# A change to a kernel

A Trainium2 kernel in Tile. Each change is traced through the code before it is run; then its result is given, and at the end why.

## The inputs

From the reference program:

~~~python
kernel_name = 'mk_seq_postln_d1_jaxref_r4_fd8ac3'
~~~

The reference program's inputs, by name, type and shape:

~~~text
L0_attn_hidden_states: float32 [2, 2048, 512]
L0_attn_Wq: float32 [512, 1024]
L0_attn_Wk: float32 [512, 1024]
L0_attn_Wv: float32 [512, 2048]
L0_attn_Wg: float32 [512, 2048]
L0_attn_Ws: float32 [512, 1024]
L0_attn_Wo: float32 [2048, 512]
L0_attn_g_norm_weight: float32 [128]
L0_ffn_W1: float32 [2048, 512]
L0_ffn_W2: float32 [512, 2048]
L0_ffn_W3: float32 [2048, 512]
~~~

## The kernel

This version passes the check below. Parts that the changes do not touch are left out, as marked.

~~~python
from contextlib import ExitStack
from itertools import chain
import concourse.bass as bass
import concourse.tile as tile
from concourse import mybir
from concourse.masks import make_identity, make_upper_triangular
from concourse._compat import with_exitstack
F32 = mybir.dt.float32
AF = mybir.ActivationFunctionType
ALU = mybir.AluOpType
AX = mybir.AxisListType
PSUM = bass.MemoryType.PSUM
P = 128
D = 512
KC = D // P
H = 16
DK = 64
DV = 128
M = 64
HG = 4
NG = H // HG
NQ = 4
TH = P // 2
HALVES = (slice(0, TH), slice(TH, P))
FF = 2048
NFB = FF // P
NPB = NFB // 2
NSET = NFB // 4
HD = D // 2
TQ = 2 * P
EPS = 1e-5
CLAMP = 32.0
# ... lines 33 to 49 left out
):
    nc = tc.nc
    B, T, _ = x.shape
    NCB = T // P
    NCH = B * NCB
    of = out.rearrange("b t d -> (b t) d")
    NBLK = NCB // 4
    const = ctx.enter_context(tc.tile_pool(name="const", bufs=1))
    small = ctx.enter_context(tc.tile_pool(name="small", bufs=4))
    ident = const.tile([P, P], F32, name="ident")
    make_identity(nc, ident)
    causal3 = const.tile([P, P + TH], F32, name="causal")
    causal = causal3[:, 0:P]
    make_upper_triangular(nc, causal, val=1.0, diag=True)
    nc.gpsimd.tensor_copy(causal3[:, P:], causal3[:, 0:TH])
    mhalf = const.tile([P, 2 * NQ], F32, name="mhalf")
    nc.gpsimd.memset(mhalf, -0.5)
    gn = const.tile([P, 1], F32, name="gn")
    nc.sync.dma_start(out=gn, in_=gnw.rearrange("(p o) -> p o", o=1))
    within = const.tile([P, TH], F32, name="within")
    for h in HALVES:
        nc.gpsimd.tensor_copy(within[h], causal[h, h])
    within_b = within.rearrange("p (o q t) -> p o q t", o=1, q=1).to_broadcast([P, 2, NQ, TH])
    def row_stats(src):
        st = small.tile([P, 6], F32, name="st")
        nc.vector.bn_stats(st, src)
        mv = small.tile([P, 2], F32, name="mv")
        nc.vector.bn_aggr(mv, st)
        rs = small.tile([P, 1], F32, name="lrs")
        nc.gpsimd.tensor_scalar(rs, mv[:, 1:2], 1.0, EPS, ALU.mult, ALU.add)
        nc.gpsimd.tensor_tensor(rs, rs, mhalf[:, 0:1], ALU.pow)
        return mv[:, 0:1], rs
    def normalize(t, stats):
        nc.vector.tensor_scalar(t, t, *stats, ALU.subtract, ALU.mult)
    LEFT = {1: 0, 2: 1, 3: 6, 4: 2, 5: 3, 6: 4, 7: 5}
    RIGHT = {1: 0, 2: 1, 3: 2, 4: 6, 5: 3, 6: 4, 7: 5}
    SUM = {1: "c1", 6: "c1", 7: "c1", 4: "c1", 5: "c2", 3: "c2", 2: "c3"}
    dram = ctx.enter_context(tc.tile_pool(name="dram", bufs=1, space=bass.MemoryType.DRAM))
    w2s = [dram.tile([P, 7, HD], F32, name=f"w2s{hb}") for hb in range(NPB)]
    w13s = [dram.tile([P, 7, 7, 2, P], F32, name=f"w13s{p}") for p in range(NSET)]
    fxd = [dram.tile([P, 7, 7, 2 * P], F32, name=f"fxd{j}") for j in range(NBLK)]
    yb = {(j, r, b): dram.tile([P, 2, 2, 2 * P], F32, name=f"yb{j}{r}{b}") for j in range(NBLK - 1) for r in range(2) for b in range(2)}
    yl = dram.tile([P, 7, 2, 2, 2 * P], F32, name="yl")
    yd = [dram.tile([P, D], F32, name=f"yd{n}") for n in range(NCH)]
    wp = ctx.enter_context(tc.tile_pool(name="wp", bufs=1))
    xp = ctx.enter_context(tc.tile_pool(name="xp", bufs=2))
    hp = ctx.enter_context(tc.tile_pool(name="hp", bufs=1))
    pch = ctx.enter_context(tc.tile_pool(name="pch", bufs=1, space=PSUM))
    NU = NBLK * NSET
    OUTER = (1, 2, 5, 3, 6, 7, 4)
    DELAY = 9
    FILL = {("q", 1): 0, ("q", 5): 1, ("q", 2): 1, ("q", 6): 1, ("q", 7): 2, ("q", 3): 1, ("q", 4): 1}
    FILL |= {("v", 1): 0, ("v", 6): 1, ("v", 5): 1, ("v", 2): 1, ("v", 7): 1, ("v", 3): 1, ("v", 4): 1}
    FIRST = sum(FILL.values())
    INNER = (1, 5, 6, 2, 7, 3, 4)
    BLOCK = {1: 0, 2: 0, 5: 3, 7: 3, 6: 1, 3: 1, 4: 2}
    ENDS = (2, 7, 3, 4)
    def sums(pool, width, name):
        return {c: pool.tile([P, width], F32, name=name + c, tag=c, bufs=2 if c == "c1" else 1) for c in ("c1", "c2", "c3")}
    xb, acc, res, h, wt = {}, {}, {}, {}, []
    def open_x(name, outer, width):
        t = wp.tile([P, 7, 2, width], F32, name=name).rearrange("p a b c -> p (a b c)")
        for i, m in enumerate(outer):
            xb[RIGHT[m]] = t[:, i * 7 * TQ : (i + 1) * 7 * TQ].rearrange("p (k t) -> p k t", t=TQ)
            load_x(0, RIGHT[m])
    def open_acc(names, **where):
        t = where.pop("pool", hp).tile([P, len(names), 4, 2 * TQ], F32, name="acc" + names, bufs=1, **where)
        for i, n in enumerate(names):
            acc[n] = t[:, i]
    def load_x(blk, at):
        nc.sync.dma_start(out=xb[at], in_=fxd[blk][:, at])
    def load_w(u, i):
        t = xp.tile([P, 7, 2, P], F32, name="xb")
        nc.sync.dma_start(out=t, in_=w13s[u % NSET][:, LEFT[OUTER[i]]])
        return t
    later = []
    def after(slots, f):
        later.append([slots, f])
    def slot():
        for e in later:
            e[0] -= 1
        for e in [e for e in later if e[0] <= 0]:
            later.remove(e)
            e[1]()
    def silu(h, at, src):
        if at == 11:
            h["hid"] = fp.tile([P, 2, 7, 2 * TQ], F32, name="hid")
            h["a21"] = fp.tile([P, 2, 2 * TQ], F32, name="a21", bufs=1)
# ... lines 138 to 144 left out
        def piece(i):
            nc.gpsimd.tensor_tensor(o[:, i], o[:, i], lin[:, i], ALU.mult)
            if at == 12:
                nc.gpsimd.tensor_tensor(hid[:, i, 5], hid[:, i, 0], a21[:, i], ALU.subtract)
            elif at == 22:
                nc.gpsimd.tensor_tensor(hid[:, i, 3], a21[:, i], hid[:, i, 2], ALU.add)
                nc.gpsimd.tensor_tensor(hid[:, i, 4], hid[:, i, 3], hid[:, i, 0], ALU.subtract)
            elif at == 21:
                nc.gpsimd.tensor_tensor(hid[:, i, 6], hid[:, i, 1], hid[:, i, 4], ALU.subtract)
        for i in range(2):
            after(2 + i, lambda i=i: piece(i))
    def up(u, h):
# ... lines 157 to 159 left out
        def add(into, s, b, first=None):
            nc.vector.tensor_tensor(into[:, b], s, (into if first is None else first)[:, b], ALU.add)
        for i, m in enumerate(OUTER):
# ... lines 163 to 170 left out
            if i == 3:
                h["w2"] = w2p.tile([P, 2, 7, HD], F32, name="w2t")
                for j in range(2):
                    nc.sync.dma_start(out=h["w2"][:, j], in_=w2s[p + j * NSET])
            c = sums(pch, 2 * TQ, "")
            for k in INNER:
                s = c[SUM[k]]
# ... lines 178 to 200 left out
    def down(u, h):
        blk, p = divmod(u, NSET)
        for k in range(4):
            if p == 0:
                if blk == 0:
                    t = hp.tile([P, 2, D], F32, name="res", tag="h3", bufs=4)
# ... lines 207 to 225 left out
                def finish(rows=rows, stats=stats):
                    for (t, n), st in zip(rows, stats):
                        normalize(t, st)
                        nc.sync.dma_start(out=of[n * P : (n + 1) * P, :], in_=t)
                after(12, finish)
    def last_block():
        j = NBLK - 1
        n = KC * 2 * TQ
        room = fp.tile([P, 2, 7, 2 * TQ], F32, name="room", tag="hid").rearrange("p a b c -> p (a b c)")
# ... lines 235 to 240 left out
        rows = w2p.tile([P, 2, 7, HD], F32, name="rows", tag="w2t").rearrange("p a b c -> p (a b c)")
        todo = [(b, k) for k in range(2) for b in range(2)]
        rows = [rows[:, i * D : (i + 1) * D] for i in range(4)]
# ... lines 244 to 246 left out
        for i, (b, k) in enumerate(todo):
            tp = pdn.tile([P, KC, P], F32, name="tpy", tag=("c2", "c3")[i % 2])
# ... lines 249 to 261 left out
        for m in range(7):
            t = ip.tile([P, 2, 2, TQ], F32, name="inner")
# ... lines 264 to 274 left out
    with ExitStack() as att:
        keep = att.enter_context(tc.tile_pool(name="keep", bufs=1))
        c2 = att.enter_context(tc.tile_pool(name="c2", bufs=2))
        c1 = att.enter_context(tc.tile_pool(name="c1", bufs=1))
        yp = att.enter_context(tc.tile_pool(name="yp", bufs=8))
        wpo = att.enter_context(tc.tile_pool(name="wpo", bufs=1))
        pps = att.enter_context(tc.tile_pool(name="pps", bufs=1, space=PSUM))
        ps = [pps.tile([P, 2, 512], F32, name=f"ps{i}") for i in range(2)]
        def bank(at, width=P):
            return ps[at // 2][:, at % 2].rearrange("p (i t) -> p i t", t=width)
        def banks(at, width=P):
            return ps[at // 2].rearrange("p b (i t) -> p b i t", t=width)
        def flat(at):
            return ps[at // 2].rearrange("p b (i t) -> p (b i) t", t=P)
        within_scores = [ps[1 - k].rearrange("p j (k i t) -> p k j i t", k=2, t=TH)[:, 0] for k in range(2)]
        pn = ps[1].rearrange("p j (k i m) -> p k j i m", k=2, m=M)[:, 0]
        hk = [keep.tile([P, NQ, M], F32, name=f"hk{s}") for s in range(3)]
        hv = [keep.tile([P, NQ, DV], F32, name=f"hv{s}") for s in range(2)]
        zc = keep.tile([1, NQ, P], F32, name="zc")
        xd = [dram.tile([P, 7, 2, P], F32, name=f"xd{n}") for n in range(NCB)]
        QUARTERS = [(i, j, HALVES[j], s, HALVES[s], HALVES[s ^ j]) for i in range(NQ) for j in range(2) for s in range(2)]
        OPENS = (1, 2, 5)
        def settle(sums):
            nc.scalar.copy(small.tile([P, 1], F32, name="seen", bufs=1), sums)
        class Weights:
            def __init__(self, name, parts, raw=None, pool=wp):
                width = sum(p[1] for p in parts)
                self.t = pool.tile([P, 7, 2, width], F32, name=name)
                self.low = c1.tile([P, 2, width], F32, name="low", tag="low")
# ... lines 304 to 310 left out
                            out=dst[:, :, at : at + n],
                            in_=src(j)[:, i * n : (i + 1) * n].rearrange("(c p) f -> p c f", p=P),
                        )
                    at += n
            def sums(self, k):
                t, low = self.t, self.low
                second = nc.vector if self.raw is None else nc.gpsimd
                if k == 0:
                    if self.raw is not None:
                        self.raw(t[:, 0:3])
                        self.raw(low)
                    nc.vector.tensor_tensor(t[:, 3], low, t[:, 2], ALU.add)
                elif k == 1:
                    second.tensor_tensor(t[:, 5], t[:, 0], low, ALU.subtract)
                elif k == 2:
                    nc.vector.tensor_tensor(t[:, 4], t[:, 3], t[:, 0], ALU.subtract)
                else:
                    second.tensor_tensor(t[:, 6], t[:, 1], t[:, 4], ALU.subtract)
        def rows_of(src, g, width):
            return lambda j: src[j * HD : (j + 1) * HD, g * width : (g + 1) * width]
        def load_qks(g):
            return Weights("wqks", [(rows_of(a, g, HG * DK), P) for a in (wq, wk, ws)])
        def load_vg(g):
            return Weights("wvg", [(rows_of(a, g, HG * DV), HD) for a in (wv, wg)])
        def load_o(g):
            def scaled(a):
                nc.gpsimd.tensor_scalar(a, a, gn, 0.5, ALU.mult, ALU.mult)
            at = g * HG * DV
            return Weights("wo_", [(lambda j: wo[at + 2 * j * DV : at + (2 * j + 2) * DV, :], HD)], scaled, wpo)
        def right_factor(dst, tp):
            nc.scalar.copy(dst[:, 0:2].rearrange("p s c t -> p (s c) t"), tp[:, 0:4])
            nc.scalar.copy(dst[:, 2], tp[:, 6:8])
            b12 = tp[:, 4:6]
            nc.vector.tensor_tensor(dst[:, 3], b12, dst[:, 0], ALU.subtract)
            nc.vector.tensor_tensor(dst[:, 5], dst[:, 2], b12, ALU.subtract)
            nc.gpsimd.tensor_tensor(dst[:, 4], dst[:, 2], dst[:, 3], ALU.subtract)
            nc.gpsimd.tensor_tensor(dst[:, 6], dst[:, 1], dst[:, 4], ALU.subtract)
        class Unit:
            def __init__(self, width, multiply):
                self.multiply, self.kept = multiply, {}
                for c in ("c1", "c2", "c3"):
                    t = pch.tile([P, 512], F32, name=c, tag=c, bufs=2 if c == "c1" else 1)
                    setattr(self, c, t[:, 0:width])
            def sum(self, k):
                return getattr(self, SUM[k])
            def product(self, k):
                self.multiply(self.sum(k), k)
            def into(self, t, k):
                s = self.sum(k)
                if k in (1, 5, 6):
                    width = s.shape[1]
                    self.kept[k] = c1.tile([P, 512], F32, name=f"kept{k}")[:, 0:width]
                    nc.scalar.copy(self.kept[k], s)
                elif k == 4:
                    nc.scalar.copy(t[:, 2], s)
                else:
                    to, other = {2: (0, 1), 7: (3, 5), 3: (1, 6)}[k]
                    nc.vector.tensor_tensor(t[:, to], s, self.kept[other], ALU.add)
        class Step:
            def __init__(self, g, n):
                self.g, self.n, self.first, self.final = g, n, n == 0, n == NCB - 1
            def load_x(self):
                self.xb = xp.tile([P, 7, 2, P], F32, name="xb")
                if self.g:
                    nc.sync.dma_start(out=self.xb, in_=xd[self.n])
                    return
                self.xin = []
                for b in range(2):
                    t = yp.tile([P, D], F32, name="xin", tag="rows")
                    nc.sync.dma_start(out=t, in_=x[b, self.n * P : (self.n + 1) * P, :])
                    self.xin.append(t)
            def make_x(self):
                if self.g:
                    return
                tp = flat(0)
                for b in range(2):
                    for c in range(KC):
                        nc.tensor.transpose(tp[:, b * KC + c, :], self.xin[b][:, c * P : (c + 1) * P], ident)
                right_factor(self.xb, tp)
                nc.sync.dma_start(out=xd[self.n], in_=self.xb)
            def q(self, k):
                if k == 1:
                    self.t1 = c1.tile([P, NQ, 3 * P], F32, name="t1")
                    self.uq = Unit(3 * P, self.multiply_q)
                self.uq.product(k)
                self.uq.into(self.t1, k)
            def multiply_q(self, out, k):
                wt = w["qks"].t
                for c in range(2):
                    xk, wk_ = self.xb[:, RIGHT[k], c, :], wt[:, LEFT[k], c, :]
                    for i in range(3):
                        a, b = (wk_[:, i * P : (i + 1) * P], xk) if i < 2 else (xk, wk_[:, 2 * P :])
                        nc.tensor.matmul(
                            out[:, i * P : (i + 1) * P], lhsT=a, rhs=b,
                            start=(k in OPENS and c == 0 and i == 0), stop=(c == 1), skip_group_check=True,
                        )
            def exp_s(self):
                self.e = self.e2 = c2.tile([P, NQ, P], F32, name="e")
                nc.vector.tensor_scalar(self.e, self.t1[:, :, 2 * P :], -CLAMP, CLAMP, ALU.max, ALU.min)
                if not self.first:
                    self.e2 = c1.tile([P, NQ, P], F32, name="e2", tag="e2")
                    nc.scalar.activation(self.e2, self.e, AF.Exp)
                    nc.gpsimd.tensor_tensor(self.e2[0:1], self.e2[0:1], zc, ALU.add)
                nc.scalar.activation(self.e, self.e, AF.Exp)
            def v(self, k):
                if k == 1:
                    self.t2 = c2.tile([P, NQ, 512], F32, name="t2")
                    self.uv = Unit(512, self.multiply_v)
                self.uv.product(k)
                self.uv.into(self.t2, k)
            def multiply_v(self, out, k):
                for c in range(2):
                    nc.tensor.matmul(
                        out, lhsT=self.xb[:, RIGHT[k], c, :], rhs=w["vg"].t[:, LEFT[k], c, :],
                        start=(k in OPENS and c == 0), stop=(c == 1), skip_group_check=True,
                    )
            def value(self, i, j):
                return self.t2[:, i, j * DV : (j + 1) * DV]
            def tanh(self):
                self.th = c1.tile([P, NQ, HD], F32, name="th", tag="big")
                nc.scalar.activation(self.th, self.t2[:, :, HD:], AF.Tanh, scale=0.5)
            def silu(self):
                gate = self.t2[:, :, HD:]
                nc.vector.scalar_tensor_tensor(gate, self.th, 1.0, gate, ALU.add, ALU.mult)
            def k_transposed(self):
                for i in range(NQ):
                    nc.tensor.transpose(bank(0)[:, i, :], self.t1[:, i, P : 2 * P], ident)
                self.kr = c1.tile([P, NQ, P], F32, name="kr")
                nc.scalar.copy(self.kr, bank(0))
            def e_transposed(self):
                for i in range(NQ):
                    nc.tensor.transpose(bank(3)[:, i, :], self.e[:, i, :], ident)
                self.eT = c2.tile([P, NQ, P], F32, name="eT")
                nc.scalar.copy(self.eT, bank(3))
            def running_sum(self):
                p = pch.tile([P, 512], F32, name="running", tag="c3").rearrange("p (i t) -> p i t", t=P)
                for j, h in enumerate(HALVES):
                    nc.tensor.matmul(p[:, :, h], lhsT=(causal, causal3[:, TH:])[j], rhs=self.e2[:, :, h], start=True, stop=True)
                z = c1.tile([P, NQ, P], F32, name="z", tag="z")
                nc.scalar.copy(z, p)
                self.z = z
                if not self.final:
                    for at, h in zip((P - 1, TH - 1), HALVES):
                        nc.sync.dma_start(out=zc[:, :, h], in_=z[at : at + 1, :, h])
                self.iz = c1.tile([P, NQ, P], F32, name="iz")
            def reciprocal(self, half):
                h = slice(2 * half, 2 * half + 2)
                nc.vector.reciprocal(self.iz[:, h], self.z[:, h])
            def scores(self):
                q, k = self.t1[:, :, 0:P], self.t1[:, :, P : 2 * P]
                for i, j, h, s, t, _ in QUARTERS:
                    nc.tensor.matmul(within_scores[0][t, j, i], lhsT=k[h, i, t], rhs=q[h, i, t], start=True, stop=True)
                self.a1 = c1.tile([P, 2, NQ, TH], F32, name="a1", tag="e2")
                nc.vector.tensor_tensor(self.a1, within_scores[0], within_b, ALU.mult)
            def share_of_keys(self):
                pk = [pch.tile([P, 512], F32, name="pk", tag=f"c{2 + s}")[:, 0 : NQ * M].rearrange("p (i m) -> p i m", m=M) for s in range(2)]
                for i, j, h, s, t, _ in QUARTERS:
                    nc.tensor.matmul(pk[s][h, i], lhsT=self.kr[t, i, h], rhs=self.e[t, i, h], start=True, stop=True)
                self.hk = hk[0], hk[1], hk[2]
                hk[0], hk[2] = hk[2], hk[0]
                self.taken_in(self.hk[1], None if self.first else self.hk[0], pk[0])
                if not self.final:
                    self.taken_in(self.hk[2], self.hk[1], pk[1])
            def taken_in(self, to, state, share):
                if state is None:
                    nc.scalar.copy(to, share)
                else:
                    nc.vector.tensor_tensor(to, state, share, ALU.add)
            def slots(self):
                for i, j, h, s, t, o in QUARTERS:
                    nc.tensor.matmul(
                        pn[o, j, i], lhsT=self.a1[t, j, i], rhs=self.e[t, i, h], start=(i == 0), stop=False,
                        skip_group_check=True,
                    )
                settle(pn[:, 1, NQ - 1, 0:1])
            def state_slots(self):
                for i, j, h, s, t, o in QUARTERS:
                    if s or not self.first:
                        nc.tensor.matmul(
                            pn[o, j, i], lhsT=self.t1[h, i, t], rhs=self.hk[s][h, i], start=False, stop=True,
                            skip_group_check=True,
                        )
            def softmax(self):
                self.r = r = c1.tile([P, NQ, 2 * M], F32, name="r")
                nc.vector.tensor_tensor(
                    r.rearrange("p q (j m) -> p j q m", j=2), pn,
                    self.iz.rearrange("p q (j m) -> p j q m", j=2), ALU.mult,
                )
                self.r8 = r.rearrange("p q (j m) -> p (q j) m", j=2)
                mx = small.tile([P, 2 * NQ], F32, name="mx", bufs=2)
                nc.vector.tensor_reduce(mx, self.r8, AX.X, ALU.max)
                mxb = mx.rearrange("p (h o) -> p h o", o=1).to_broadcast([P, 2 * NQ, M])
                nc.vector.tensor_tensor(self.r8, self.r8, mxb, ALU.subtract)
                nc.scalar.activation(r, r, AF.Exp, scale=DK**-0.5)
            def softmax_sum(self):
                self.sm = small.tile([P, 2 * NQ], F32, name="sm")
                nc.vector.tensor_reduce(self.sm, self.r8, AX.X, ALU.add)
                nc.vector.reciprocal(self.sm, self.sm)
                nc.gpsimd.tensor_tensor(self.r, self.r, self.iz, ALU.mult)
            def softmax_end(self):
                smb = self.sm.rearrange("p (h o) -> p h o", o=1).to_broadcast([P, 2 * NQ, M])
                nc.vector.tensor_tensor(self.r8, self.r8, smb, ALU.mult)
            def r_transposed(self):
                for i in range(NQ):
                    nc.tensor.transpose(bank(0)[:, i, :], self.r[:, i, :], ident)
                self.rT = c1.tile([P, NQ, P], F32, name="rT")
                nc.scalar.copy(self.rT, bank(0))
            def scores2(self):
                for i, j, h, s, t, o in QUARTERS:
                    nc.tensor.matmul(
                        within_scores[1][t, j, i], lhsT=self.eT[h, i, t], rhs=self.rT[h, i, o], start=True, stop=True,
                    )
                self.a2 = c1.tile([P, 2, NQ, TH], F32, name="a2", tag="big")
                nc.vector.tensor_tensor(self.a2, within_scores[1], within_b, ALU.mult)
            def share_of_values(self):
                pv = [bank(s) for s in range(2)]
                for i, j, h, s, t, _ in QUARTERS:
                    nc.tensor.matmul(
                        pv[s][h, i], lhsT=self.e[t, i, h], rhs=self.value(i, j)[t], start=True, stop=True,
                    )
                self.taken_in(hv[1], None if self.first else hv[0], pv[0])
            def values(self):
                self.po = [
                    pch.tile([P, 512], F32, name="po", tag=f"c{2 + j}").rearrange("p (i t) -> p i t", t=DV) for j in range(2)
                ]
                for i, j, h, s, t, o in QUARTERS:
                    nc.tensor.matmul(
                        self.po[j][o, i], lhsT=self.a2[t, j, i], rhs=self.value(i, j)[t], start=(i == 0), stop=False,
                        skip_group_check=True,
                    )
                settle(self.po[1][:, NQ - 1, 0:1])
            def state_values(self):
                for i, j, h, s, t, o in QUARTERS[::-1]:
                    if s or not self.first:
                        nc.tensor.matmul(
                            self.po[j][o, i], lhsT=self.rT[h, i, o], rhs=hv[s][h, i], start=False, stop=True,
                            skip_group_check=True,
                        )
            def state(self):
                if not self.final:
                    self.taken_in(hv[0], hv[1], bank(1))
            def gated(self):
                sq = c1.tile([P, 2, NQ, DV], F32, name="sq", tag="big")
                self.gj = self.t2[:, :, HD:].rearrange("p q (j d) -> p j q d", d=DV)
                every = slice(0, P)
                moves = [(0, every, every), (1, HALVES[0], HALVES[1]), (1, HALVES[1], HALVES[0])]
                for j, to, at in moves:
                    nc.scalar.activation(sq[to, j], self.po[j][at], AF.Square)
                for j, to, at in moves:
                    nc.vector.tensor_tensor(self.gj[to, j], self.po[j][at], self.gj[to, j], ALU.mult)
                ss = small.tile([P, 2 * NQ], F32, name="ss")
                nc.vector.tensor_reduce(ss, sq.rearrange("p j q d -> p (j q) d"), AX.X, ALU.add)
                self.state()
                nc.gpsimd.tensor_scalar(ss, ss, 1.0 / DV, EPS, ALU.mult, ALU.add)
                nc.gpsimd.tensor_tensor(ss, ss, mhalf, ALU.pow)
                ssb = ss.rearrange("p (j q o) -> p j q o", j=2, o=1).to_broadcast([P, 2, NQ, DV])
                nc.gpsimd.tensor_tensor(self.gj, self.gj, ssb, ALU.mult)
            def load_rows(self):
                self.rows, self.stats = [], {}
                for b in range(2):
                    t = yp.tile([P, D], F32, name="rows", tag="rows")
                    n = self.n
                    nc.sync.dma_start(out=t, in_=yd[b * NCB + n] if self.g else x[b, n * P : (n + 1) * P, :])
                    self.rows.append(t)
            def o_transposed(self):
                tp = flat(0)
                for b in range(2):
                    for i in range(2):
                        for j in range(2):
                            at = HD + j * DV
                            nc.tensor.transpose(
                                tp[:, b * 4 + i * 2 + j, :], self.t2[:, 2 * i + b, at : at + DV], ident
                            )
                self.ob = c1.tile([P, 7, 2, P], F32, name="ob")
                right_factor(self.ob, tp)
            def o(self, k):
                if k == 1:
                    self.uo = Unit(HD, self.multiply_o)
                self.uo.product(k)
                to = {1: (0, 0), 2: (0, 0), 5: (1, 1), 6: (0, 1), 3: (0, 1), 7: (1, 1), 4: (1, 0)}[k]
                y_ = self.rows[to[1]][:, to[0] * HD : (to[0] + 1) * HD]
                nc.vector.tensor_tensor(y_, self.uo.sum(k), y_, ALU.add)
            def multiply_o(self, out, k):
                for c in range(2):
                    nc.tensor.matmul(
                        out, lhsT=self.ob[:, RIGHT[k], c, :], rhs=w["o"].t[:, LEFT[k], c, :],
                        start=(k in OPENS and c == 0), stop=(c == 1), skip_group_check=True,
                    )
            def row_stats(self, b):
                if self.g == NG - 1:
                    self.stats[b] = row_stats(self.rows[b])
            def normalize(self):
                if self.g == NG - 1:
                    for b in range(2):
                        normalize(self.rows[b], self.stats[b])
            def store_rows(self):
                for b in range(2):
                    nc.sync.dma_start(out=yd[b * NCB + self.n], in_=self.rows[b])
        hm = hp.tile([P, P], F32, name="hm")
        nc.sync.dma_start(out=hm, in_=had)
        def load_row(src, at):
            t = yp.tile([P, D], F32, name="raw", tag="rows")
            nc.sync.dma_start(out=t, in_=src[at * P : (at + 1) * P])
            return t
        def first_sums(eng, dst, a11, a12, a21, a22):
            eng.tensor_tensor(dst[:, 0], a21, a22, ALU.add)
            eng.tensor_tensor(dst[:, 2], a11, a21, ALU.subtract)
            eng.tensor_tensor(dst[:, 1], dst[:, 0], a11, ALU.subtract)
            eng.tensor_tensor(dst[:, 3], a12, dst[:, 1], ALU.subtract)
        def second_sums(eng, dst, b11, b12, b21, b22):
            eng.tensor_tensor(dst[0], b12, b11, ALU.subtract)
            eng.tensor_tensor(dst[2], b22, b12, ALU.subtract)
            eng.tensor_tensor(dst[1], b22, dst[0], ALU.subtract)
            eng.tensor_tensor(dst[3], b21, dst[1], ALU.subtract)
        def up_weights():
            todo = [(p, i, half) for p in range(NSET) for i in range(2) for half in range(2)]
            def load(p, i, half):
                return [load_row((w1, w3)[i], p + NSET * (2 * half + q)) for q in range(2)]
            def inner(d, src, at, n):
                t = hp.tile([P, 4, 2, P], F32, name="inner", tag="h3", bufs=4)[:, :, 0:n]
                first_sums(nc.vector, t, *(src(r, c) for r in range(2) for c in range(2)))
                o = d[:, at : at + n].rearrange("p m k t -> p k m t")
                for c in range(2):
                    nc.sync.dma_start(out=o[:, c], in_=src(0, c))
                nc.sync.dma_start(out=o[:, 2], in_=src(1, 1))
                for k in range(4):
                    nc.sync.dma_start(out=o[:, 3 + k], in_=t[:, k])
            def sums(d, wt):
                outer = hp.tile([P, 4, 2, 2, P], F32, name="outer", tag="h2")
# ... lines 640 to 654 left out
            both = hp.tile([P, 2, 2, 2, 2, 2, P], F32, name="both", tag="h1")
# ... lines 656 to 683 left out
        def down_weights():
            for pair in ((0, 2), (1, 3)):
                wh = hp.tile([P, 2, NFB, P], F32, name="wh", tag="h1")
                t0 = None
                def product(n):
                    nc.tensor.matmul(bank(0), lhsT=hm, rhs=t0, start=True, stop=True)
                    nc.scalar.copy(wh[:, n // 4, n % 4 * 4 : n % 4 * 4 + 4], bank(0))
                def load(n):
                    t = yp.tile([P, D], F32, name="raw", tag="rows")
                    at = n % 4 * D
                    nc.sync.dma_start(out=t, in_=w2[pair[n // 4] * P : (pair[n // 4] + 1) * P, at : at + D])
                    return t
                raw = load(0)
                for n in range(8):
# ... lines 698 to 702 left out
                    t0 = hp.tile([P, 4, P], F32, name="t0", tag="h3", bufs=4)
# ... lines 704 to 710 left out
                for i in range(2):
                    ping = hp.tile([P, NFB, P], F32, name="ping", tag="h2")
# ... lines 713 to 721 left out
                for hb in range(NPB):
                    b11, b21, b12, b22 = (wh[:, i, hb + h * NPB] for i in range(2) for h in range(2))
                    t = hp.tile([P, 4, P], F32, name="t", tag="h3", bufs=4)
# ... lines 725 to 736 left out
        def rows_transposed(step):
# ... lines 738 to 742 left out
            t = hp.tile([P, 2, KC, P], F32, name="yT", tag="h1")
# ... lines 744 to 750 left out
        def rows_transposed_last(step):
            n = step.n
            tp = flat(0)
            for b in range(2):
                for c in range(KC):
                    nc.tensor.transpose(tp[:, b * KC + c, :], step.rows[b][:, c * P : (c + 1) * P], ident)
            t = c1.tile([P, 2, KC, P], F32, name="yT", tag="low")
            nc.scalar.copy(t.rearrange("p b c t -> p (b c) t"), tp)
            b11, b12, b21, b22 = (t[:, b, 2 * r : 2 * r + 2] for r in range(2) for b in range(2))
            made = [c1.tile([P, 2, 2, P], F32, name="made", tag=tag) for tag in ("z", "e2")]
            made = [t[:, k] for t in made for k in range(2)]
            second_sums(nc.gpsimd, made, b11, b12, b21, b22)
            at = n % 2 * P
            o = yl[:, :, :, n % 4 // 2, at : at + P]
            for m, src in enumerate((b11, b21, b22)):
                nc.sync.dma_start(out=o[:, m], in_=src)
            for k in range(4):
                nc.sync.dma_start(out=o[:, 3 + k], in_=made[k])
        def block(j):
            def load(r, c):
                t = hp.tile([P, 2, 2, TQ], F32, name="yq", tag="h3", bufs=4)
                nc.sync.dma_start(out=t, in_=yb[j, r, c])
                return t
            halves = hp.tile([P, 2, 4, TQ], F32, name="halves", tag="h2")
            made = []
            def inner(m, src):
                t = halves[:, len(made) % 2]
                made.append(m)
                second_sums(nc.vector, [t[:, k] for k in range(4)], *(src[:, r, c] for r in range(2) for c in range(2)))
                o = fxd[j][:, m]
                nc.sync.dma_start(out=o[:, 0:2], in_=src[:, :, 0])
                nc.sync.dma_start(out=o[:, 2], in_=src[:, 1, 1])
                nc.sync.dma_start(out=o[:, 3:7], in_=t)
            def outer(o, a, b):
                for c in range(2):
                    nc.vector.tensor_tensor(o[:, c], a[:, c], b[:, c], ALU.subtract)
                    yield
            b11, b12, b22, b21 = load(0, 0), load(0, 1), load(1, 1), load(1, 0)
            yield
            yield
            inner(0, b11)
            yield
            yield from outer(b11, b12, b11)
            inner(3, b11)
            yield
            yield from outer(b12, b22, b12)
            inner(5, b12)
            yield
            inner(2, b22)
            yield
            yield from outer(b22, b22, b11)
            inner(4, b22)
            yield
            inner(1, b21)
            yield
            yield from outer(b21, b21, b22)
            inner(6, b21)
        def work():
            for _ in range(4):
                yield
            yield from up_weights()
            while not y["second"]:
                yield
            yield from down_weights()
        y = {"second": False, "place": 0}
        pieces = [work()]
        ups = None
        steps = [Step(g, n) for g in range(NG) for n in range(NCB)]
        w, nw = {}, {}
        def run(new, now, before, old):
            def do(step, name, *args):
                if step is not None:
                    getattr(step, name)(*args)
            def main(name, k):
                if now is not None:
                    getattr(now, name)(k)
                elif before is not None:
                    for _ in range(FILL[name, k]):
                        next(ups)
            def work_on(place):
                y["place"] = place
                next(pieces[0], None)
            def more():
                if old is not None and old.g == NG - 1 and old.n >= NCB - 4:
                    work_on(1)
            g = now.g if now is not None else NG
            last = now is not None and now.final and g + 1 < NG
            o_last = old is not None and old.final and old.g + 1 < NG
            opens = now is not None and now.first
            o_opens = o_last or now is steps[0]
            changes = opens and now is not steps[0]
            late = [nw["vg"].sums] if now is steps[0] else []
            if opens:
                w["qks"] = nw.pop("qks")
            main("q", 1)
            do(old, "o", 3)
            if new is not steps[1]:
                do(new, "load_x")
            main("q", 2)
            do(new, "make_x")
            y["second"] = new is not None and new.g > 0
            work_on(2)
            if changes:
                nw["vg"].sums(0)
            main("q", 5)
            work_on(3)
            if changes:
                nw["vg"].sums(1)
            main("q", 6)
            do(old, "o", 6)
            do(before, "r_transposed")
            if changes:
                nw["vg"].sums(2)
            main("q", 7)
            work_on(4)
            if changes:
                nw["vg"].sums(3)
            main("q", 3)
            main("q", 4)
            do(old, "o", 7)
            do(old, "row_stats", 1)
            if last:
                nw["qks"] = load_qks(g + 1)
            if now is steps[-1]:
                wt.append(load_w(0, 0))
                open_x("wqks", OUTER[:3], 3 * P)
            do(now, "exp_s")
            for f in late:
                f(0)
            if opens:
                w["vg"] = nw.pop("vg")
            main("v", 1)
            more()
            do(before, "load_rows")
            do(now, "k_transposed")
            do(old, "o", 4)
            do(old, "row_stats", 0)
            do(now, "e_transposed")
            if o_last:
                nw["o"] = load_o(old.g + 1)
            do(now, "running_sum")
            do(now, "scores")
            do(before, "scores2")
            do(now, "share_of_keys")
            do(now, "slots")
            do(before, "share_of_values")
            do(now, "reciprocal", 0)
            do(old, "normalize")
            do(old, "store_rows")
            do(before, "values")
            do(now, "state_slots")
            do(before, "state_values")
            do(before, "gated")
            for f in late:
                f(2)
            main("v", 6)
            more()
            for f in late:
                f(1)
            main("v", 5)
            do(now, "reciprocal", 1)
            main("v", 2)
            more()
            for f in late:
                f(3)
            if last:
                nw["qks"].sums(0)
            main("v", 7)
            do(now, "softmax")
            main("v", 3)
            more()
            if o_opens:
                nw["o"].sums(0)
            do(now, "softmax_sum")
            if o_opens:
                nw["o"].sums(1)
            do(before, "o_transposed")
            if o_opens:
                nw["o"].sums(2)
                nw["o"].sums(3)
            do(now, "softmax_end")
            main("v", 4)
            if last:
                nw["vg"] = load_vg(g + 1)
                nw["qks"].sums(1)
            do(now, "tanh")
            if before is not None and before.first:
                w["o"] = nw.pop("o")
            do(before, "o", 1)
            if last:
                nw["qks"].sums(2)
            do(before, "o", 5)
            more()
            do(now, "silu")
            do(before, "o", 2)
            if last:
                nw["qks"].sums(3)
            next(pieces[0], None)
            if old is not None and old.g == NG - 1 and NCB - 4 <= old.n < NCB - 2:
                rows_transposed_last(old)
            if old is not None and old.g == NG - 1 and old.n < NCB - 4:
                rows_transposed(old)
                if old.n % 4 == 3:
                    pieces[0] = chain(pieces[0], block(old.n // 4))
        with tc.manual_schedule(
            engines={mybir.EngineType.PE, mybir.EngineType.DVE, mybir.EngineType.Activation, mybir.EngineType.Pool}
        ):
            steps[0].load_x()
            nw["qks"] = load_qks(0)
            steps[1].load_x()
            nw["vg"] = load_vg(0)
            nw["o"] = load_o(0)
            steps[0].make_x()
            for k in range(4):
                nw["qks"].sums(k)
            N = len(steps)
            for i in range(N + 2):
                if i == N:
                    open_x("wvg", OUTER[3:], 4 * P)
                    open_acc("ux", tag="h1")
                    ups = up(0, h)
                run(*(steps[j] if 0 <= j < N else None for j in (i + 1, i, i - 1, i - 2)))
            for _ in pieces[0]:
                pass
    fp = ctx.enter_context(tc.tile_pool(name="fhid", bufs=2, reuse_waits="tile"))
    w2p = ctx.enter_context(tc.tile_pool(name="fw2", bufs=2, reuse_waits="tile"))
    ip = ctx.enter_context(tc.tile_pool(name="finn", bufs=1, reuse_waits="tile"))
    pdn = ctx.enter_context(tc.tile_pool(name="pdn", bufs=1, reuse_waits="tile", space=PSUM))
    with tc.manual_schedule(
        engines={mybir.EngineType.PE, mybir.EngineType.DVE, mybir.EngineType.Activation, mybir.EngineType.Pool}
    ):
        last, queue, done = last_block(), [], 0
        next(last)
        def next_down():
            while queue:
                if next(queue[0], 0) is None:
                    return
                queue.pop(0)
        for u in range(NU):
            if u:
                h = {}
                ups = up(u, h)
            for n in range(0 if u else FIRST, 49):
                next(ups)
                slot()
                if n % 6 == 1 if u else n in range(24, 36, 2):
                    next(last, None)
                while done < ((u - 1) * 49 + n + 1 - DELAY) * 4 // 7:
                    next_down()
                    done += 1
                    slot()
            for _ in ups:
                pass
            queue.append(down(u, h))
        while done < NU * 28:
            if done == (NU - 1) * 28:
                while later:
                    slot()
            next_down()
            done += 1
            slot()
        next_down()
        while later:
            slot()
_INS = [
    "L0_attn_hidden_states", "L0_attn_Wq", "L0_attn_Wk", "L0_attn_Wv", "L0_attn_Wg",
    "L0_attn_Ws", "L0_attn_Wo", "L0_attn_g_norm_weight", "L0_ffn_W1", "L0_ffn_W2", "L0_ffn_W3",
]
def _hadamard(np):
    i = np.arange(P)
    ones = np.zeros((P, P), np.int64)
    for k in range(7):
        ones += ((i[:, None] >> k) & 1) & ((i[None, :] >> k) & 1)
    scale = np.float32(1 / np.sqrt(FF))
    return np.where(ones % 2 == 0, scale, -scale).astype(np.float32)
def kernel(**inputs):
    import numpy as np
    import concourse.bacc as bacc
    from concourse.bass_utils import run_bass_kernel_spmd
    nc = bacc.Bacc("TRN2", target_bir_lowering=False, num_devices=1)
    arrays, args = {}, []
    def given(name, a):
        a = np.ascontiguousarray(a)
        arrays[name] = a
        args.append(nc.dram_tensor(name, a.shape, mybir.dt.from_np(a.dtype), kind="ExternalInput").ap())
# ... lines 1036 to 1039 left out
    args.append(nc.dram_tensor("out_0", shape, F32, kind="ExternalOutput").ap())
# ... lines 1041 to 1045 left out
~~~

## The check

Each version is built for the chip and then run in the instruction-level simulator with its race detector on. The run must end, and the outputs must be finite and agree with the reference within bounds. A version can fail by a data race, a semaphore race, a deadlock, NaN or inf, wrong values, a read of memory that it has not written, or a refusal by the build. The simulator fills memory that was never written with NaN and refuses most reads of bytes that still belong to an earlier tile. Tile gives a tile its slot at its first write; tiles of one tag take their slots in the order in which the code first writes them, while other ready work may be reordered; a deadlock over slots is found when the kernel is built.

## Change 1, to the kernel above

~~~diff
--- before.py
+++ after.py
@@ -443,7 +443,7 @@
                 self.eT = c2.tile([P, NQ, P], F32, name="eT")
                 nc.scalar.copy(self.eT, bank(3))
             def running_sum(self):
-                p = pch.tile([P, 512], F32, name="running", tag="c3").rearrange("p (i t) -> p i t", t=P)
+                p = pch.tile([P, 512], F32, name="running", tag="c1", bufs=2).rearrange("p (i t) -> p i t", t=P)
                 for j, h in enumerate(HALVES):
                     nc.tensor.matmul(p[:, :, h], lhsT=(causal, causal3[:, TH:])[j], rhs=self.e2[:, :, h], start=True, stop=True)
                 z = c1.tile([P, NQ, P], F32, name="z", tag="z")
@@ -885,18 +885,18 @@
             do(now, "k_transposed")
             do(old, "o", 4)
             do(old, "row_stats", 0)
-            do(now, "e_transposed")
             if o_last:
                 nw["o"] = load_o(old.g + 1)
-            do(now, "running_sum")
             do(now, "scores")
             do(before, "scores2")
             do(now, "share_of_keys")
-            do(now, "slots")
             do(before, "share_of_values")
-            do(now, "reciprocal", 0)
+            do(now, "e_transposed")
+            do(now, "running_sum")
             do(old, "normalize")
             do(old, "store_rows")
+            do(now, "reciprocal", 0)
+            do(now, "slots")
             do(before, "values")
             do(now, "state_slots")
             do(before, "state_values")
~~~

### Trace

1. The diff, hunk by hunk.
   - `running_sum`: the PSUM tile `p` moves from pool `pch` tag `c3` (one slot) to tag `c1` with `bufs=2`. Shape `[P, 512]` F32 is unchanged, one bank.
   - `run`: `e_transposed` (writes `bank(3)`, `eT`) moves from before `scores` to after `share_of_values`.
   - `run`: `running_sum` (reads `e2`, writes `p`, `z`, `zc`) moves from before `scores` to just after `e_transposed`.
   - `run`: `slots` and `reciprocal 0` move after `store_rows`, before `values`.

2. Tag `c1` of `pch`, steady trip. Question: is a slot free for `running`? Live at the start is the old step's `uo.c1`, opened by `o 1` in the previous trip. `q 1` opens `uq.c1`, last read at `q 4`. `v 1` opens `uv.c1` in the slot that `uq.c1` frees, and it lives until `v 4`. `do(old, "o", 4)` is the last read of `uo.c1` and stands before `running_sum` in the new order. One slot is therefore free, and `nc.scalar.copy(z, p)` empties it before `before.o 1` needs it. The tag's `bufs=2` agrees with `Unit`. No shortage here.

3. Accumulation flags for the new bank. `uv.c1` has an open group (`v 1` started it; 6, 7, 4 add later). On the chip `start` clears written-bits only over its own bank and quadrants. `p` is another slot, hence another bank, so `uv.c1` keeps its bits. The two `start=True` matmuls of `running_sum` write disjoint columns and neither accumulates later. Harmless.

4. Reads moved relative to writers. `kr`, read by `share_of_keys`, comes from `k_transposed`, still earlier. `z`, read by `reciprocal 0`, comes from `running_sum`, still earlier. `now.eT` is read only by `scores2` in the next trip. `pn` is first written by `slots`, now after `e_transposed` has used `bank(3)` and the ScalarE copy has emptied it; `state_slots` still follows `slots`. Names and order hold.

5. SBUF tags in pool `c1` (`bufs=1`). Two tiles share tag `e2`: in `exp_s`, `self.e2 = c1.tile([P, NQ, P], F32, name="e2", tag="e2")`, and in `scores`, `self.a1 = c1.tile([P, 2, NQ, TH], F32, name="a1", tag="e2")`. Question: is `e2` dead when `a1` is first written?
   - The last reader of `e2` is `running_sum`: `rhs=self.e2[:, :, h]`, on PE.
   - The old order was `running_sum`, then `scores`: dead in time.
   - The new order is `scores`, ..., `running_sum`: `e2` is still live at `nc.vector.tensor_tensor(self.a1, within_scores[0], within_b, ALU.mult)`.

6. Trip i=0 (`n == 0`): `self.e = self.e2 = c2.tile(...)`, so no tile of tag `e2` from `exp_s` exists, and `a1` gets the slot. The trip gets past this point.

7. Trip i=1 (`n == 1`, not first). `exp_s` takes the single `e2` slot after the last `a1` is released. Then, with engines in written order under `tc.manual_schedule` for PE, DVE, Activation and Pool:
   - DVE: the `a1` multiply waits for release of `e2`, that is for the `running_sum` matmuls on PE.
   - PE: `scores` matmuls, `scores2` matmuls, `share_of_keys`, `share_of_values`, `e_transposed`, `running_sum`.
   
   Can PE reach `running_sum` without the `a1` multiply?

8. First obstacle: `share_of_values` writes `bank(0)` and `bank(1)`, which are `ps[0]`. `within_scores[1]` is `ps[1 - 1]`, also `ps[0]`, with columns 0 to 255 of both banks. It is read by the DVE multiply into `a2`, which is queued behind the `a1` multiply; VectorE is strict FIFO per the Trainium skill's PSUM page. PE stops there.

9. Second obstacle, without the previous step: `e_transposed` writes `bank(3)`, that is `ps[1][:, 1]`, all 512 columns. `within_scores[0]` is `ps[1]` columns 0 to 255 of both banks, still to be read by the `a1` multiply. The transposes must wait for that multiply, and `running_sum` follows them on PE.

10. The cycle is therefore: `a1` multiply, waits for release of `e2`, waits for `running_sum` matmuls, behind `e_transposed` on PE, waits for the `a1` multiply. No second slot exists, since neither `tile` call gives `bufs` and the pool has `bufs=1`. The omitted lines touch neither tile of this step.

11. Remaining places. `normalize` and `store_rows` now precede `reciprocal 0` on DVE; they use `rows` and `stats` only. `zc` is filled by the DMA from `z` and read in the next trip's `exp_s`, still ordered. `settle` is unchanged. No further fault.

12. Weighing: the bank choice for `running` is sound, and no wrong value or stale read appears. The slot cycle on tag `e2` arises at the first step with `n > 0`, whatever the timing, and is met while slots are assigned in the build. The forecast is a deadlock.

Verdict before the run: it deadlocks (chance of passing: 3 in 100).

### Result

The version deadlocked.

~~~text
DeadlockException: Deadlock detected!
Tile wqks_5995 (needed by I-5997, InstDMACopy from kernel.py::310) is waiting for a slot of tag 'wqks' (without tag= or offset=, a tile's tag is its name) of pool 'wp' (bufs=1); all of that tag's slots are held by wqks_205.
Tile wvg_6254 (needed by I-6256, InstDMACopy from kernel.py::310) is waiting for a slot of tag 'wvg' (without tag= or offset=, a tile's tag is its name) of pool 'wp' (bufs=1); all of that tag's slots are held by wvg_224.
Tile wo__6775 (needed by I-6777, InstDMACopy from kernel.py::310) is waiting for a slot of tag 'wo_' (without tag= or offset=, a tile's tag is its name) of pool 'wpo' (bufs=1); all of that tag's slots are held by wo__234.
Tile low_6255 (needed by I-6259, InstDMACopy from kernel.py::310) is waiting for a slot of tag 'low' (without tag= or offset=, a tile's tag is its name) of pool 'c1' (bufs=1); all of that tag's slots are held by low_5996.
Tile raw_1185 (needed by I-1186, InstDMACopy from kernel.py::613) is waiting for a slot of tag 'rows' of pool 'yp' (bufs=8); all of that tag's slots are held by raw_816, raw_818, rows_581, rows_583, rows_934, rows_936, xin_836, xin_838.
Tile a1_607 (needed by I-608, InstTensorTensor from kernel.py::464) is waiting for a slot of tag 'e2' of pool 'c1' (bufs=1); all of that tag's slots are held by e2_569.
If the tiles on a line above must be live at the same time, raise bufs= for their tag or give some of them another tag.
  line 1041, in kernel: with tile.TileContext(nc) as tc:
~~~

## Trying a fix

Steps 5 to 10 found this: `a1_607`, needed by I-608 at line 464, waits for tag `e2` (bufs=1), held by `e2_569`. The repair needs a slot idle from `scores` to `slots`; tag `r` is, has equal size, and leaves the new order intact.

~~~diff
--- before.py
+++ after.py
@@ -461,5 +461,5 @@
                 for i, j, h, s, t, _ in QUARTERS:
                     nc.tensor.matmul(within_scores[0][t, j, i], lhsT=k[h, i, t], rhs=q[h, i, t], start=True, stop=True)
-                self.a1 = c1.tile([P, 2, NQ, TH], F32, name="a1", tag="e2")
+                self.a1 = c1.tile([P, 2, NQ, TH], F32, name="a1", tag="r")
                 nc.vector.tensor_tensor(self.a1, within_scores[0], within_b, ALU.mult)
             def share_of_keys(self):
~~~

The previous step's `r` is last read by `r_transposed`, before `scores`, and the next `r` is first written by `softmax`, after `slots` has read `a1`. Both tiles take 512 floats per partition, so no space is added. The `a1` multiply then no longer waits for `running_sum`, and the cycle opens. The remaining risk is a second slot or PSUM fault hidden by the first; the other tags appear to be released in written order, so a pass is likely. Chance of passing: 90 in 100.

The patched version passed the check.

The run confirms that the build now finds slots for all tiles and that the outputs agree; the patched version was not run on a chip. The patch cures the fault and keeps the whole change. It seems to add no order: `scores` already follows `r_transposed` on PE, and `softmax` already reads what `slots` wrote. Moving `running_sum` back before `scores` is another place to mend, but it would undo part of the change.

## Why change 1 failed

The deciding rule, from the message: a tile waits while all slots of its tag are held. With engines in written order, the release of a slot may not rest on an instruction that itself waits, directly or through an engine's queue, for the write that needs the slot. Before the change `running_sum`, the last reader of `e2`, stood ahead of `scores`, so `e2` was dead when `a1` was first written.

On a chip. The build stops while the instructions are being ordered, so no program exists and nothing reaches a chip.

The trace in hindsight. The forecast was right, with the right cause. Steps 5, 7 and 10 decided it. Step 5 is false in "Two tiles share tag `e2`": three creations in the printed code use it, the third being `made` in `rows_transposed_last`, which plays no part this early. Step 10's "The omitted lines touch neither tile" is a guess about unseen lines. Step 11 is inexact in placing `store_rows` on DVE: its DMAs are issued by `nc.sync`, and only `normalize` runs on DVE. That does not touch the verdict. The patched version keeps the `c1` change for `running`, which bears out steps 2 and 3 as far as the check goes.

To carry over. When a call is moved later past another under written-order engines, list the tiles of which it is the last reader. For each, check that no tile that needs the same slot is first written between the old and new positions, if the moved call must wait for that write, directly or through its engine's queue.
